# Raw Bass kernel for masked 16-head attention feeding a quantised gated FFN, software-pipelined over five engines with hand-placed semaphores

A Trainium2 kernel in raw Bass, reviewed for correctness before it was run.

## The reference

~~~python
import numpy as np
import jax
import jax.numpy as jnp
def _softmax(x, axis=-1):
    return jax.nn.softmax(x, axis=axis)
def _gelu(x):
    return jax.nn.gelu(x, approximate=True)
def _silu(x):
    return jax.nn.silu(x)
def _sigmoid(x):
    return jax.nn.sigmoid(x)
def _layernorm(x, axis=-1, eps=1e-05):
    m = jnp.mean(x, axis=axis, keepdims=True)
    v = jnp.var(x, axis=axis, keepdims=True)
    return (x - m) / jnp.sqrt(v + eps)
def _scatter_add(tgt, idx, src, axis=0):
    return tgt.at[idx].add(src)
def _segment_sum(src, seg, n):
    return jax.ops.segment_sum(src, seg, n)
kernel_name = 'mk_adaln_ffn_d1_seqx_r8_3888e0'
def setup_inputs(seed: int=0):
    np.random.seed(seed)
    _w = jnp.asarray
    def _rec_inputs():
        import jax
        import jax.numpy as jnp
        _rk = jax.random.key(seed)
        x = 7.22e-05 + 1 * jax.random.normal(jax.random.fold_in(_rk, 1), (8, 128, 256), jnp.float32)
        _lenS = 128 - jax.random.randint(jax.random.fold_in(_rk, 7), (8,), 0, max(1, 128 // 4) + 1, jnp.int32)
        _lenS2 = 128 - jax.random.randint(jax.random.fold_in(_rk, 8), (8,), 0, max(1, 128 // 4) + 1, jnp.int32)
        cond_2048 = jax.random.bernoulli(jax.random.fold_in(_rk, 11), 0.8975, (8, 256)).astype(jnp.float32)
        return (x, cond_2048)
    x, cond_2048 = _rec_inputs()
    def _L0_cond_setup():
        import jax, jax.numpy as jnp
        import numpy as np
        import math
        D_MODEL = 128
        NUM_HEAD = 16
        NEG_INF = -1e+30
        key = jax.random.key(seed)
        k_x, k_m, k_q, k_k, k_v = jax.random.split(key, 5)
        B, C, T = (4, D_MODEL, 256)
        x = jax.random.normal(k_x, (B, C, T), dtype=jnp.float32)
        mask = (jax.random.uniform(k_m, (B, T)) < 0.9).astype(jnp.float32)
        limit = math.sqrt(6.0 / (C + C))
        Wq = jax.random.uniform(k_q, (C, C), minval=-limit, maxval=limit, dtype=jnp.float32)
        Wk = jax.random.uniform(k_k, (C, C), minval=-limit, maxval=limit, dtype=jnp.float32)
        Wv = jax.random.uniform(k_v, (C, C), minval=-limit, maxval=limit, dtype=jnp.float32)
        b = jnp.zeros((1,), dtype=jnp.float32)
        return {'x': x, 'mask': mask, 'Wq': Wq, 'Wk': Wk, 'Wv': Wv, 'b': b}
    _L0_cond_all = _L0_cond_setup()
    _L0_cond_in = {k: v for k, v in _L0_cond_all.items() if k in ('Wq', 'Wk', 'Wv', 'b')}
    del _L0_cond_all
    def _L0_ffn_setup():
        import jax, jax.numpy as jnp
        import numpy as np
        EPS = 1e-05
        RMS_EPS = 1e-06
        def activation_quant(x, num_bits=8):
            qn = -2 ** (num_bits - 1)
            qp = 2 ** (num_bits - 1) - 1
            xf = x.astype(jnp.float32)
            s = qp / jnp.clip(jnp.max(jnp.abs(xf), axis=-1, keepdims=True), EPS, None)
            return (jnp.clip(jnp.round(xf * s), qn, qp) / s).astype(x.dtype)
        def weight_quant(w):
            wf = w.astype(jnp.float32)
            s = 1.0 / jnp.clip(jnp.mean(jnp.abs(wf)), EPS, None)
            return (jnp.clip(jnp.round(wf * s), -1.0, 1.0) / s).astype(w.dtype)
        def bit_linear(x, w):
            qx = x + jax.lax.stop_gradient(activation_quant(x) - x)
            qw = w + jax.lax.stop_gradient(weight_quant(w) - w)
            return jnp.einsum('bsh,oh->bso', qx, qw)
        def rms_norm(x, weight, eps=RMS_EPS):
            xf = x.astype(jnp.float32)
            var = jnp.mean(xf * xf, axis=-1, keepdims=True)
            return weight * (xf * jax.lax.rsqrt(var + eps)).astype(x.dtype)
        key = jax.random.key(seed)
        k1, k2, k3, k4 = jax.random.split(key, 4)
        B, S, H, I = (2, 256, 256, 1024)
        scale = 1.0 / np.sqrt(H)
        return {'x': jax.random.normal(k1, (B, S, H), dtype=jnp.float32), 'w_gate': jax.random.normal(k2, (I, H), dtype=jnp.float32) * scale, 'w_up': jax.random.normal(k3, (I, H), dtype=jnp.float32) * scale, 'w_down': jax.random.normal(k4, (H, I), dtype=jnp.float32) * (1.0 / np.sqrt(I)), 'ln_weight': jnp.ones((I,), dtype=jnp.float32)}
    _L0_ffn_all = _L0_ffn_setup()
    _L0_ffn_in = {k: v for k, v in _L0_ffn_all.items() if k in ('w_gate', 'w_up', 'w_down', 'ln_weight')}
    del _L0_ffn_all
    return {'x': x, 'cond_2048': cond_2048, 'L0_cond_Wq': _L0_cond_in['Wq'], 'L0_cond_Wk': _L0_cond_in['Wk'], 'L0_cond_Wv': _L0_cond_in['Wv'], 'L0_cond_b': _L0_cond_in['b'], 'L0_ffn_w_gate': _L0_ffn_in['w_gate'], 'L0_ffn_w_up': _L0_ffn_in['w_up'], 'L0_ffn_w_down': _L0_ffn_in['w_down'], 'L0_ffn_ln_weight': _L0_ffn_in['ln_weight']}
def reference(x, cond_2048, L0_cond_Wq, L0_cond_Wk, L0_cond_Wv, L0_cond_b, L0_ffn_w_gate, L0_ffn_w_up, L0_ffn_w_down, L0_ffn_ln_weight):
    import jax
    import jax.numpy as jnp
    def _L0_cond_ref(x, mask, Wq, Wk, Wv, b):
        import jax, jax.numpy as jnp
        import numpy as np
        import math
        D_MODEL = 128
        NUM_HEAD = 16
        NEG_INF = -1e+30
        B, C, T = x.shape
        H = NUM_HEAD
        Dh = C // H
        def proj(W):
            y = jnp.einsum('oc,bct->bto', W, x)
            return y.reshape(B, T, H, Dh).transpose(0, 2, 1, 3)
        Q, K, V = (proj(Wq), proj(Wk), proj(Wv))
        att = jnp.einsum('bhqd,bhkd->bhqk', Q, K) * (1.0 / math.sqrt(Dh))
        att = att + b[0]
        m = mask[:, None, None, :]
        att = att * m + (1.0 - m) * NEG_INF
        att = jax.nn.softmax(att, axis=-1)
        y = jnp.einsum('bhqk,bhkd->bhqd', att, V)
        y = y.transpose(0, 2, 1, 3).reshape(B, T, C)
        return y.transpose(0, 2, 1)
    def _L0_ffn_ref(x, w_gate, w_up, w_down, ln_weight):
        import jax, jax.numpy as jnp
        import numpy as np
        EPS = 1e-05
        RMS_EPS = 1e-06
        def activation_quant(x, num_bits=8):
            qn = -2 ** (num_bits - 1)
            qp = 2 ** (num_bits - 1) - 1
            xf = x.astype(jnp.float32)
            s = qp / jnp.clip(jnp.max(jnp.abs(xf), axis=-1, keepdims=True), EPS, None)
            return (jnp.clip(jnp.round(xf * s), qn, qp) / s).astype(x.dtype)
        def weight_quant(w):
            wf = w.astype(jnp.float32)
            s = 1.0 / jnp.clip(jnp.mean(jnp.abs(wf)), EPS, None)
            return (jnp.clip(jnp.round(wf * s), -1.0, 1.0) / s).astype(w.dtype)
        def bit_linear(x, w):
            qx = x + jax.lax.stop_gradient(activation_quant(x) - x)
            qw = w + jax.lax.stop_gradient(weight_quant(w) - w)
            return jnp.einsum('bsh,oh->bso', qx, qw)
        def rms_norm(x, weight, eps=RMS_EPS):
            xf = x.astype(jnp.float32)
            var = jnp.mean(xf * xf, axis=-1, keepdims=True)
            return weight * (xf * jax.lax.rsqrt(var + eps)).astype(x.dtype)
        h = jax.nn.silu(bit_linear(x, w_gate)) * bit_linear(x, w_up)
        h = rms_norm(h, ln_weight)
        return bit_linear(h, w_down)
    x = x + _L0_ffn_ref(_L0_cond_ref(x, cond_2048, L0_cond_Wq, L0_cond_Wk, L0_cond_Wv, L0_cond_b), L0_ffn_w_gate, L0_ffn_w_up, L0_ffn_w_down, L0_ffn_ln_weight)
    return x
_drawn_inputs = setup_inputs
def setup_inputs(seed=0):
    import zlib
    import numpy as np
    out = dict(_drawn_inputs(seed))
    spreads = {'L0_ffn_ln_weight': (1.0, 0.2)}
    factors = {}
    for name, (base, spread) in spreads.items():
        noise = np.random.default_rng([zlib.crc32(name.encode()), seed]).standard_normal(out[name].shape)
        drawn = base * np.exp(spread * noise) if base else spread * noise
        out[name] = jnp.asarray(drawn.astype(out[name].dtype))
    for name, factor in factors.items():
        out[name] = (out[name] * factor).astype(out[name].dtype)
    return out
~~~

## The kernel

A first version; none has passed the check yet.

The kernel computes the whole layer on one core: QKV projections, masked softmax attention, 8-bit activation and ternary weight quantisation, the gated FFN with RMS norm, and the residual. Scores run in bf16 with Q and K split into three parts. The parts are stacked with bias rows and negated-max rows, so that transposed scores come out ready for `Exp`. A loop over `n` and eight slots `k` overlaps the stages of neighbouring batches. One PSUM bank, `misc`, is handed round serially through `misc_free`, and the FFN follows as a second pipeline.

~~~python
import concourse.bass as bass
from concourse import mybir
from contextlib import ExitStack
B, C, T = 8, 128, 256
NH, DH = 16, 8
I = 1024
P = 128
NHP = NH // 2
QT = T // P
SLOTS = 7
SCALE = 1.0 / DH ** 0.5
NEG = 1.0e30
EPS = 1e-5
RMS_EPS = 1e-6
QMAX = 127.0
MAGIC = 12582912.0
NP_RING = 6
def adaln_ffn_kernel(nc, x, cond, wqT, wkT, wvT, att_b, wgT, wuT, wdT, ln_w, out):
    f32 = mybir.dt.float32
    bf16 = mybir.dt.bfloat16
    ALU = mybir.AluOpType
    ACT = mybir.ActivationFunctionType
    AX = mybir.AxisListType
    k_scr = nc.dram_tensor("k_scr", (B, SLOTS, 2, DH, NHP * T), bf16).ap()
    q_scr = nc.dram_tensor("q_scr", (B, SLOTS, 2, DH, NHP * T), bf16).ap()
    ctx = ExitStack()
    with ctx:
        def sb(name, shape, dt):
            return ctx.enter_context(nc.sbuf_tensor(name, shape, dt))
        def pb(name, shape, dt):
            return ctx.enter_context(nc.psum_tensor(name, shape, dt))
        def sem(name):
            return ctx.enter_context(nc.semaphore(name))
        x_sb = sb("x_sb", [P, B, T], f32)
        mask_bc = sb("mask_bc", [P, B, T], f32)
        mask8 = sb("mask8", [B, T], f32)
        b8 = sb("b8", [B, 1], f32)
        bias_t = sb("bias_t", [B, 4, T], f32)
        bias_parts = sb("bias_parts", [B, 3, T], bf16)
        ones8 = sb("ones8", [B, 1, T], bf16)
        zeros8 = sb("zeros8", [B, 1, T], bf16)
        wqk_sb = sb("wqk_sb", [P, 2, C], f32)
        wv_sb = sb("wv_sb", [P, C], f32)
        ident_f = sb("ident_f", [P, P], f32)
        ident_b = sb("ident_b", [P, P], bf16)
        ones_f = sb("ones_f", [P, P], f32)
        qk_f = sb("qk_f", [P, 2, T], f32)
        qk_r = sb("qk_r", [P, 2, T], f32)
        parts = sb("parts", [P, 2, 2, 3, T], bf16)
        k_st = [sb(f"k_st{r}", [P, NHP, T], bf16) for r in range(3)]
        q_bd = [sb(f"q_bd{r}", [P, 2, NHP, T], bf16) for r in range(3)]
        v_pad = [sb(f"v_pad{r}", [P, QT, NH, 32], f32) for r in range(3)]
        maxes = sb("maxes", [P, 2, 2, 16], f32)
        nm_t = sb("nm_t", [P, 2, 16], f32)
        nm_parts = sb("nm_parts", [P, QT, 2, 3, 4], bf16)
        nm_rows = sb("nm_rows", [24, 2, QT * P], bf16)
        probs = sb("probs", [P, NP_RING, 2, T], f32)
        y_raw = sb("y_raw", [P, 2, T], f32)
        y_rec = sb("y_rec", [P, 4, 4, 2], f32)
        y_n = sb("y_n", [P, QT, C], f32)
        y_amax = sb("y_amax", [P, B], f32)
        y_step = sb("y_step", [P, B], f32)
        y_qs = sb("y_qs", [P, B], f32)
        y_m = sb("y_m", [P, T], f32)
        y_q = sb("y_q", [P, T], bf16)
        ffn_x = sb("ffn_x", [P, QT, B, C], bf16)
        w_f = sb("w_f", [P, 3, 2048], f32)
        w_q = sb("w_q", [P, 3, 2048], bf16)
        w_junk = sb("w_junk", [P, 2048], f32)
        w_abs = sb("w_abs", [P, 3], f32)
        w_mean = sb("w_mean", [P, 3], f32)
        w_inv = sb("w_inv", [P, 3], f32)
        ln_bc = sb("ln_bc", [P, I], f32)
        g_scale = sb("g_scale", [P, B], f32)
        u_scale = sb("u_scale", [P, B], f32)
        u_sq = sb("u_sq", [P, B], f32)
        silu_g = sb("silu_g", [P, 2, 512], f32)
        hid = sb("hid", [P, 2, 2, 512], f32)
        hid_sq = sb("hid_sq", [P, 512], f32)
        h_ssq = sb("h_ssq", [P, B, 2], f32)
        hw = sb("hw", [P, 2, I], f32)
        h_amax = sb("h_amax", [P, B], f32)
        h_ms = sb("h_ms", [P, B], f32)
        half_neg = sb("half_neg", [P, 1], f32)
        rms_eps = sb("rms_eps", [P, 1], f32)
        h_kr = sb("h_kr", [P, B], f32)
        h_rs = sb("h_rs", [P, B], f32)
        h_ikr = sb("h_ikr", [P, B], f32)
        h_lim = sb("h_lim", [P, B], f32)
        h_qs = sb("h_qs", [P, B], f32)
        h_os = sb("h_os", [P, B], f32)
        h_m = sb("h_m", [P, I], f32)
        h_q = sb("h_q", [P, 2, I], bf16)
        h_T = sb("h_T", [P, 2, 8, P], bf16)
        o_sb = sb("o_sb", [P, 2, T], f32)
        bank = [pb(f"bank{n}", [P, 512], f32) for n in range(4, 8)]
        s_ps = pb("s_ps", [P, 2, 2, 2, T], f32)
        t_ps = [bank[0], bank[1]]
        y_ps = bank[2]
        misc = bank[3]
        misc_b = misc[:, :].bitcast(bf16)
        consts_in = sem("consts_in")
        x_in = sem("x_in")
        x_in2 = sem("x_in2")
        w_in = sem("w_in")
        mask_in = sem("mask_in")
        const_rows = sem("const_rows")
        scr_in = [sem(f"scr_in{r}") for r in range(2)]
        stack_in = [sem(f"stack_in{r}") for r in range(3)]
        nm_in = [sem(f"nm_in{r}") for r in range(2)]
        out_done = sem("out_done")
        zeroed = sem("zeroed")
        ident_ready = sem("ident_ready")
        bias_step = sem("bias_step")
        small_const = sem("small_const")
        abs_done = sem("abs_done")
        wsum_ready = sem("wsum_ready")
        wscale_step = sem("wscale_step")
        wq_step = sem("wq_step")
        qk_ready = sem("qk_ready")
        qk_copied = sem("qk_copied")
        k_masked = sem("k_masked")
        hi_ready = sem("hi_ready")
        parts_step = sem("parts_step")
        v_ready = sem("v_ready")
        v_padded = sem("v_padded")
        s_ready = sem("s_ready")
        s_maxed = sem("s_maxed")
        nm_step = sem("nm_step")
        nmT_ready = sem("nmT_ready")
        nm_rows_ready = sem("nm_rows_ready")
        t_ready = sem("t_ready")
        exp_done = sem("exp_done")
        pv_done = sem("pv_done")
        y_raw_ready = sem("y_raw_ready")
        yT_ready = sem("yT_ready")
        yn_step = sem("yn_step")
        ync_ready = sem("ync_ready")
        yq_scale = sem("yq_scale")
        ym_ready = sem("ym_ready")
        yq_ready = sem("yq_ready")
        yqT_ready = sem("yqT_ready")
        ffn_x_ready = sem("ffn_x_ready")
        misc_free = sem("misc_free")
        scales_ready = sem("scales_ready")
        gu_ready = sem("gu_ready")
        silu_done = sem("silu_done")
        hid_done = sem("hid_done")
        sq_done = sem("sq_done")
        hw_done = sem("hw_done")
        amax_done = sem("amax_done")
        amax_step = sem("amax_step")
        hs_dve = sem("hs_dve")
        hs_pool = sem("hs_pool")
        hm_done = sem("hm_done")
        hq_done = sem("hq_done")
        hT_ready = sem("hT_ready")
        hT_copied = sem("hT_copied")
        down_ready = sem("down_ready")
        o_ready = sem("o_ready")
        FIRST, LAST = -3, B + 1
        def has(b):
            return 0 <= b < B
        block = ctx.enter_context(nc.Block())
        @block.sync
        def _(sp):
            sp.dma_start(mask8[:, :], cond).then_inc(mask_in, 16)
            sp.dma_start(b8[:, :], att_b.partition_broadcast(B)).then_inc(mask_in, 16)
            sp.dma_start(wqk_sb[:, 0, :], wqT).then_inc(consts_in, 16)
            sp.dma_start(wqk_sb[:, 1, :], wkT).then_inc(consts_in, 16)
            sp.dma_start(x_sb[:, 0:4, :], x[0:4].rearrange("b c t -> c b t")).then_inc(x_in, 16)
            sp.dma_start(mask_bc[:, :, :].rearrange("p b t -> p (b t)"),
                         cond.rearrange("b t -> (b t)").partition_broadcast(P)).then_inc(consts_in, 16)
            sp.dma_start(wv_sb[:, :], wvT).then_inc(consts_in, 16)
            sp.wait_ge(small_const, 2)
            sp.wait_ge(bias_step, 8)
            for i in range(2):
                for part in range(3):
                    sp.dma_start(k_scr[:, SLOTS - 1, i, part].rearrange("b (h t) -> b h t", t=T),
                                 bias_parts[:, part:part + 1, :].to_broadcast([B, NHP, T])).then_inc(const_rows, 16)
                for scr, r0, r1, src in ((k_scr, 3, 6, ones8), (k_scr, 6, 8, zeros8),
                                         (q_scr, 0, 3, ones8), (q_scr, 3, 8, zeros8)):
                    sp.dma_start(scr[:, SLOTS - 1, i, r0:r1].rearrange("b r (h t) -> b (r h) t", t=T),
                                 src[:, :, :].to_broadcast([B, (r1 - r0) * NHP, T])).then_inc(const_rows, 16)
            def load_stacks(b):
                sp.wait_ge(scr_in[b % 2], 96 * (b // 2 + 1))
                if b == 0:
                    sp.wait_ge(const_rows, 14 * 16)
                    sp.wait_ge(zeroed, 9)
                if b >= 3:
                    sp.wait_ge(t_ready, 16 * (b - 2))
                for i in range(2):
                    sp.dma_start(q_bd[b % 3][64 * i:64 * i + 8 * SLOTS, i].rearrange("p h t -> p (h t)"),
                                 q_scr[b, :, i]).then_inc(stack_in[b % 3], 16)
                    sp.dma_start(k_st[b % 3][64 * i:64 * i + 8 * SLOTS].rearrange("p h t -> p (h t)"),
                                 k_scr[b, :, i]).then_inc(stack_in[b % 3], 16)
            def load_max_rows(b, tau):
                g = 2 * b + tau
                sp.wait_ge(nm_rows_ready, g + 1)
                for i in range(2):
                    sp.dma_start(q_bd[b % 3][64 * i + 51:64 * i + 54, i, 4 * tau:4 * tau + 4, :],
                                 nm_rows[12 * i:12 * i + 12, g % 2, :]).then_inc(nm_in[g % 2], 16)
            def store_parts(b):
                sp.wait_ge(parts_step, 3 * (b + 1))
                for scr, side in ((q_scr, 0), (k_scr, 1)):
                    src = parts[:, b % 2, side]
                    if side == 0:
                        lots = ((0, 3, src[:, 0:1, :].to_broadcast([P, 3, T])),
                                (3, 5, src[:, 1:2, :].to_broadcast([P, 2, T])), (5, 6, src[:, 2:3, :]))
                    else:
                        lots = ((0, 3, src[:, 0:3, :]), (3, 5, src[:, 0:2, :]), (5, 6, src[:, 0:1, :]))
                    for s0, s1, rows in lots:
                        sp.dma_start(scr[b, s0:s1].rearrange("s i d (h t) -> (i d h) s t", t=T), rows)\
                          .then_inc(scr_in[b % 2], 16)
            for n in range(FIRST, LAST + 1):
                if has(n + 2):
                    load_stacks(n + 2)
                if has(n):
                    load_max_rows(n, 1)
                if has(n + 1):
                    load_max_rows(n + 1, 0)
                if has(n + 3):
                    store_parts(n + 3)
            for b in range(B):
                sp.wait_ge(o_ready, b + 1)
                sp.dma_start(out[b], o_sb[:, b % 2, :]).then_inc(out_done, 16)
            sp.wait_ge(out_done, 16 * B)
        @block.gpsimd
        def _(pool):
            pool.dma_start(x_sb[:, 4:8, :], x[4:8].rearrange("b c t -> c b t")).then_inc(x_in2, 16)
            pool.dma_start(w_f[:, 0, :].rearrange("p (a n) -> p a n", a=2),
                           wgT.rearrange("(a p) n -> p a n", p=P)).then_inc(w_in, 16)
            pool.dma_start(w_f[:, 1, :].rearrange("p (a n) -> p a n", a=2),
                           wuT.rearrange("(a p) n -> p a n", p=P)).then_inc(w_in, 16)
            pool.dma_start(w_f[:, 2, :].rearrange("p (a n) -> p a n", a=8),
                           wdT.rearrange("(a p) n -> p a n", p=P)).then_inc(w_in, 16)
            pool.dma_start(ln_bc[:, :], ln_w.partition_broadcast(P)).then_inc(w_in, 16)
            pool.memset(ones8[:, :, :], 1.0).then_inc(small_const, 1)
            pool.memset(zeros8[:, :, :], 0.0).then_inc(small_const, 1)
            pool.memset(ones_f[:, :], 1.0).then_inc(small_const, 1)
            pool.memset(half_neg[:, :], -0.5).then_inc(small_const, 1)
            pool.memset(rms_eps[:, :], RMS_EPS).then_inc(small_const, 1)
            pool.memset(ident_f[:, :], 0.0).then_inc(ident_ready, 1)
            pool.memset(ident_b[:, :], 0.0).then_inc(ident_ready, 1)
            pool.wait_ge(ident_ready, 2)
            for m in (ident_f, ident_b):
                pool.affine_select(out=m[:, :], in_=m[:, :], compare_op=ALU.not_equal, fill=1.0,
                                   base=0, pattern=[[-1, P]], channel_multiplier=1).then_inc(ident_ready, 1)
            for r in range(3):
                pool.memset(k_st[r][:, :, :].bitcast(f32), 0.0).then_inc(zeroed, 1)
                pool.memset(v_pad[r][:, :, :, :], 0.0).then_inc(zeroed, 1)
            def negate_maxes(b, tau):
                g = 2 * b + tau
                m = maxes[:, b % 2, tau, :].rearrange("p (a h) -> p a h", h=4)
                part = [nm_parts[:, :, :, k, :].rearrange("p q i h -> p (q i) h") for k in range(3)]
                r = [nm_t[:, k, :].rearrange("p (a h) -> p a h", h=4) for k in range(2)]
                pool.wait_ge(s_maxed, 8 * b + 4 * tau + 4)
                if g:
                    pool.wait_ge(nmT_ready, g)
                pool.tensor_scalar(part[0], m, -1.0, None, ALU.mult).then_inc(nm_step, 1)
                pool.wait_ge(nm_step, 5 * g + 1)
                pool.tensor_tensor(r[0], m, part[0], ALU.add).then_inc(nm_step, 1)
                pool.wait_ge(nm_step, 5 * g + 2)
                pool.tensor_scalar(part[1], r[0], -1.0, None, ALU.mult).then_inc(nm_step, 1)
                pool.wait_ge(nm_step, 5 * g + 3)
                pool.tensor_tensor(r[1], r[0], part[1], ALU.add).then_inc(nm_step, 1)
                pool.wait_ge(nm_step, 5 * g + 4)
                pool.tensor_scalar(part[2], r[1], -1.0, None, ALU.mult).then_inc(nm_step, 1)
            def round_y(b):
                pool.wait_ge(ym_ready, b + 1)
                if b:
                    pool.wait_ge(yqT_ready, b)
                pool.tensor_scalar(y_q[:, :], y_m[:, :], MAGIC, None, ALU.subtract).then_inc(yq_ready, 1)
            def split_parts(b):
                lot = parts[:, b % 2]
                pool.wait_ge(hi_ready, b + 1)
                if b:
                    pool.wait_ge(parts_step, 3 * b)
                pool.tensor_tensor(qk_r[:, :, :], qk_f[:, :, :], lot[:, :, 0, :], ALU.subtract).then_inc(parts_step, 1)
                pool.wait_ge(parts_step, 3 * b + 1)
                pool.tensor_copy(lot[:, :, 1, :], qk_r[:, :, :]).then_inc(parts_step, 1)
                pool.wait_ge(parts_step, 3 * b + 2)
                pool.tensor_tensor(lot[:, :, 2, :], qk_r[:, :, :], lot[:, :, 1, :], ALU.subtract)\
                    .then_inc(parts_step, 1)
            def quantize_weights(step):
                m, k = divmod(step, 3)
                if k == 0:
                    pool.wait_ge(wscale_step, 2)
                    pool.wait_ge(abs_done, 3)
                    pool.tensor_scalar(w_f[:, m, :], w_f[:, m, :], w_inv[:, m:m + 1], 1.0, ALU.mult, ALU.min)\
                        .then_inc(wq_step, 1)
                elif k == 1:
                    pool.wait_ge(wq_step, step)
                    pool.tensor_scalar(w_f[:, m, :], w_f[:, m, :], -1.0, MAGIC, ALU.max, ALU.add).then_inc(wq_step, 1)
                else:
                    pool.wait_ge(wq_step, step)
                    pool.tensor_scalar(w_q[:, m, :], w_f[:, m, :], MAGIC, None, ALU.subtract).then_inc(wq_step, 1)
            for n in range(FIRST, LAST + 1):
                if has(n):
                    negate_maxes(n, 1)
                if has(n - 2):
                    round_y(n - 2)
                if has(n + 1):
                    negate_maxes(n + 1, 0)
                if has(n + 3):
                    b = n + 3
                    pool.wait_ge(qk_copied, b + 1)
                    if b == 0:
                        pool.wait_ge(consts_in, 64)
                    pool.tensor_tensor(qk_f[:, 1, :], qk_f[:, 1, :], mask_bc[:, b, :], ALU.mult).then_inc(k_masked, 1)
                if 0 <= n < 9:
                    quantize_weights(n)
                if has(n + 3):
                    split_parts(n + 3)
            pool.wait_ge(w_in, 64)
            def hidden_weighted(u):
                b, f = divmod(u, 2)
                pool.wait_ge(hid_done, u + 1)
                if b >= 2:
                    pool.wait_ge(hm_done, b - 1)
                pool.tensor_tensor(hw[:, b % 2, 512 * f:512 * f + 512], hid[:, b % 2, f, :],
                                   ln_bc[:, 512 * f:512 * f + 512], ALU.mult).then_inc(hw_done, 1)
            def hidden_rms(b):
                pool.wait_ge(hs_dve, 4 * b + 2)
                pool.tensor_tensor(h_rs[:, b:b + 1], h_ms[:, b:b + 1], half_neg[:, :], ALU.pow).then_inc(hs_pool, 1)
                pool.wait_ge(hs_pool, 2 * b + 1)
                pool.tensor_tensor(h_kr[:, b:b + 1], h_rs[:, b:b + 1], u_scale[:, b:b + 1], ALU.mult)\
                    .then_inc(hs_pool, 1)
            def hidden_round(b):
                pool.wait_ge(hm_done, b + 1)
                if b >= 2:
                    pool.wait_ge(hT_ready, b - 1)
                pool.tensor_scalar(h_q[:, b % 2, :], h_m[:, :], MAGIC, None, ALU.subtract).then_inc(hq_done, 1)
            for b in range(B + 1):
                if b < B:
                    hidden_weighted(2 * b)
                    hidden_weighted(2 * b + 1)
                    hidden_rms(b)
                if b >= 1:
                    hidden_round(b - 1)
        @block.scalar
        def _(act):
            act.wait_ge(w_in, 64)
            for m in range(3):
                if m:
                    act.wait_ge(abs_done, m)
                act.activation(w_junk[:, :], w_f[:, m, :], ACT.Abs, accum_out=w_abs[:, m:m + 1]).then_inc(abs_done, 1)
            def exponentials(pair):
                for e in range(2):
                    t = 2 * pair + e
                    act.wait_ge(t_ready, t + 1)
                    if t >= NP_RING:
                        act.wait_ge(pv_done, (t - NP_RING) // 2 + 1)
                    act.activation(probs[:, t % NP_RING].rearrange("p i t -> p (i t)"), t_ps[t % 2][:, :],
                                   ACT.Exp, scale=SCALE).then_inc(exp_done, 1)
            def quantize_y(b):
                act.wait_ge(yq_scale, 3 * b + 3)
                if b:
                    act.wait_ge(yq_ready, b)
                act.activation(y_m[:, :], misc[:, 0:T], ACT.Copy, bias=MAGIC, scale=y_qs[:, b:b + 1])\
                    .then_inc(ym_ready, 1)
            for n in range(FIRST, LAST + 1):
                for k in range(8):
                    pair = 8 * n + k - 2
                    if 0 <= pair < 8 * B:
                        exponentials(pair)
                    if k == 0 and has(n - 2):
                        quantize_y(n - 2)
                        act.wait_ge(ym_ready, n - 1)
                        act.sem_inc(misc_free, 1)
                    if k == 1 and has(n + 1):
                        b = n + 1
                        act.wait_ge(v_ready, b + 1)
                        if b == 0:
                            act.wait_ge(zeroed, 9)
                        if b >= 3:
                            act.wait_ge(pv_done, 8 * (b - 2))
                        vv = misc[:, 0:QT * C].rearrange("p (a s d) -> p a s d", s=2, d=DH)
                        dst = v_pad[b % 3][:, :, :, :].rearrange("p k (a s) n -> p (k a) s n", s=2)
                        for s in range(2):
                            last = act.activation(dst[:, :, s, 9 * s:9 * s + DH], vv[:, :, s, :], ACT.Copy)\
                                .then_inc(v_padded, 1)
                        act.wait_ge(v_padded, 2 * b + 2)
                        act.sem_inc(misc_free, 1)
                    if (k == 2 and has(n)) or (k == 6 and has(n + 1)):
                        b, tau = (n, 1) if k == 2 else (n + 1, 0)
                        g = 2 * b + tau
                        act.wait_ge(nmT_ready, g + 1)
                        if g >= 2:
                            act.wait_ge(nm_in[g % 2], 32 * (g // 2))
                        act.activation(nm_rows[:, g % 2, :], misc_b[0:24, 0:QT * P], ACT.Copy)\
                            .then_inc(nm_rows_ready, 1)
                        act.wait_ge(nm_rows_ready, g + 1)
                        act.sem_inc(misc_free, 1)
                    if k == 3 and has(n - 1):
                        act.wait_ge(pv_done, 8 * n)
                        if n - 1:
                            act.wait_ge(yT_ready, n - 1)
                        act.activation(y_raw[:, :, :].rearrange("p a t -> p (a t)"), y_ps[:, :], ACT.Copy)\
                            .then_inc(y_raw_ready, 1)
                    if k == 3 and has(n - 2):
                        act.wait_ge(yqT_ready, n - 1)
                        act.activation(ffn_x[:, :, n - 2, :], misc_b[:, 0:T].rearrange("p (a c) -> p a c", a=QT),
                                       ACT.Copy).then_inc(ffn_x_ready, 1)
                        act.wait_ge(ffn_x_ready, n - 1)
                        act.sem_inc(misc_free, 1)
                    if k == 4 and has(n + 3):
                        b = n + 3
                        act.wait_ge(qk_ready, b + 1)
                        if b:
                            act.wait_ge(parts_step, 3 * b - 2)
                        act.activation(qk_f[:, :, :].rearrange("p a t -> p (a t)"), misc[:, :], ACT.Copy)\
                            .then_inc(qk_copied, 1)
                        act.wait_ge(qk_copied, b + 1)
                        act.sem_inc(misc_free, 1)
                    if k == 6 and has(n + 3):
                        b = n + 3
                        act.wait_ge(k_masked, b + 1)
                        if b >= 2:
                            act.wait_ge(scr_in[b % 2], 96 * (b // 2))
                        act.activation(parts[:, b % 2, :, 0, :], qk_f[:, :, :], ACT.Copy).then_inc(hi_ready, 1)
            def silu_unit(u):
                b, f = divmod(u, 2)
                act.wait_ge(gu_ready, u + 1)
                if u >= 2:
                    act.wait_ge(hid_done, u - 1)
                act.activation(silu_g[:, f, :], s_ps[:, f, 0].rearrange("p a t -> p (a t)"), ACT.Silu,
                               scale=g_scale[:, b:b + 1]).then_inc(silu_done, 1)
            def square_unit(u):
                b, f = divmod(u, 2)
                act.wait_ge(hid_done, u + 1)
                if u:
                    act.wait_ge(sq_done, u)
                act.activation(hid_sq[:, :], hid[:, b % 2, f, :], ACT.Square, accum_out=h_ssq[:, b, f:f + 1])\
                    .then_inc(sq_done, 1)
            act.wait_ge(scales_ready, 3)
            for b in range(B + 1):
                if b < B:
                    silu_unit(2 * b)
                    silu_unit(2 * b + 1)
                if b >= 1:
                    act.wait_ge(hT_ready, b)
                    if b >= 3:
                        act.wait_ge(down_ready, b - 2)
                    act.activation(h_T[:, (b - 1) % 2].rearrange("p a t -> p (a t)"),
                                   t_ps[(b - 1) % 2][:, :].bitcast(bf16), ACT.Copy).then_inc(hT_copied, 1)
                if b < B:
                    square_unit(2 * b)
                    square_unit(2 * b + 1)
        @block.vector
        def _(dve):
            for r in range(3):
                dve.memset(q_bd[r][:, :, :, :].rearrange("p i h t -> p (i h t)").bitcast(f32), 0.0)\
                   .then_inc(zeroed, 1)
            dve.wait_ge(mask_in, 32)
            dve.tensor_scalar(bias_t[:, 0, :], mask8[:, :], 1.0, NEG, ALU.subtract, ALU.mult).then_inc(bias_step, 1)
            dve.wait_ge(bias_step, 1)
            dve.scalar_tensor_tensor(out=bias_t[:, 1, :], in0=mask8[:, :], scalar=b8[:, 0:1], in1=bias_t[:, 0, :],
                                     op0=ALU.mult, op1=ALU.add).then_inc(bias_step, 1)
            dve.wait_ge(bias_step, 2)
            dve.tensor_scalar(bias_t[:, 0, :], bias_t[:, 1, :], 1.0 / SCALE, None, ALU.mult).then_inc(bias_step, 1)
            dve.wait_ge(bias_step, 3)
            dve.tensor_copy(bias_parts[:, 0, :], bias_t[:, 0, :]).then_inc(bias_step, 1)
            dve.wait_ge(bias_step, 4)
            dve.tensor_tensor(bias_t[:, 2, :], bias_t[:, 0, :], bias_parts[:, 0, :], ALU.subtract).then_inc(bias_step, 1)
            dve.wait_ge(bias_step, 5)
            dve.tensor_copy(bias_parts[:, 1, :], bias_t[:, 2, :]).then_inc(bias_step, 1)
            dve.wait_ge(bias_step, 6)
            dve.tensor_tensor(bias_t[:, 3, :], bias_t[:, 2, :], bias_parts[:, 1, :], ALU.subtract).then_inc(bias_step, 1)
            dve.wait_ge(bias_step, 7)
            dve.tensor_copy(bias_parts[:, 2, :], bias_t[:, 3, :]).then_inc(bias_step, 1)
            dve.wait_ge(zeroed, 9)
            for r in range(3):
                ones_at = v_pad[r][:, :, :, :].rearrange("p k (a s) n -> p (k a) s n", s=2)
                for s in range(2):
                    dve.memset(ones_at[:, :, s, 9 * s + DH:9 * s + DH + 1], 1.0).then_inc(small_const, 1)
            dve.wait_ge(wsum_ready, 1)
            dve.tensor_scalar(w_mean[:, :], misc[:, 0:3], 1.0 / (I * T), EPS, ALU.mult, ALU.max).then_inc(wscale_step, 1)
            dve.wait_ge(wscale_step, 1)
            dve.sem_inc(misc_free, 1)
            dve.reciprocal(w_inv[:, :], w_mean[:, :]).then_inc(wscale_step, 1)
            for n in range(FIRST, LAST + 1):
                for k in range(8):
                    if has(n + 1):
                        b = n + 1
                        c = 8 * b + k
                        v, qt = divmod(k, 2)
                        tau, s = divmod(v, 2)
                        dve.wait_ge(s_ready, c + 1)
                        if b >= 2 and k % 4 == 0:
                            dve.wait_ge(nm_step, 5 * (2 * (b - 2) + tau) + 5)
                        dst = maxes[:, b % 2, tau, 8 * qt:8 * qt + 8].rearrange("p (i s e) -> p i s e", s=2, e=2)
                        dve.tensor_reduce(dst[:, :, s, :], s_ps[:, c % 2], AX.X, ALU.max).then_inc(s_maxed, 1)
                    if k == 5 and has(n - 1):
                        b = n - 1
                        y4 = misc[:, :].rearrange("p (a j n) -> p a j n", a=4, n=32)
                        dve.wait_ge(yT_ready, b + 1)
                        if b:
                            dve.wait_ge(ync_ready, b)
                        for s in range(2):
                            dve.reciprocal(y_rec[:, :, :, s], y4[:, :, :, 9 * s + DH]).then_inc(yn_step, 1)
                        dve.wait_ge(yn_step, 4 * b + 2)
                        yo = y_n[:, :, :].rearrange("p q (t j s d) -> p (q t) j s d", j=4, s=2, d=DH)
                        for s in range(2):
                            dve.tensor_tensor(yo[:, :, :, s, :], y4[:, :, :, 9 * s:9 * s + DH],
                                              y_rec[:, :, :, s:s + 1].to_broadcast([P, 4, 4, DH]),
                                              ALU.mult).then_inc(yn_step, 1)
                        dve.wait_ge(yn_step, 4 * b + 4)
                        dve.sem_inc(misc_free, 1)
                    if k == 7 and has(n - 1):
                        b = n - 1
                        dve.wait_ge(ync_ready, b + 1)
                        dve.tensor_reduce(y_amax[:, b:b + 1], misc[:, 0:T], AX.X, ALU.max,
                                          apply_absolute_value=True).then_inc(yq_scale, 1)
                        dve.wait_ge(yq_scale, 3 * b + 1)
                        dve.tensor_scalar(y_step[:, b:b + 1], y_amax[:, b:b + 1], EPS, 1.0 / QMAX,
                                          ALU.max, ALU.mult).then_inc(yq_scale, 1)
                        dve.wait_ge(yq_scale, 3 * b + 2)
                        dve.reciprocal(y_qs[:, b:b + 1], y_step[:, b:b + 1]).then_inc(yq_scale, 1)
            dve.tensor_scalar(g_scale[:, :], y_step[:, :], w_mean[:, 0:1], None, ALU.mult).then_inc(scales_ready, 1)
            dve.tensor_scalar(u_scale[:, :], y_step[:, :], w_mean[:, 1:2], None, ALU.mult).then_inc(scales_ready, 1)
            dve.wait_ge(scales_ready, 2)
            dve.scalar_tensor_tensor(out=u_sq[:, :], in0=u_scale[:, :], scalar=1.0 / I, in1=u_scale[:, :],
                                     op0=ALU.mult, op1=ALU.mult).then_inc(scales_ready, 1)
            dve.wait_ge(scales_ready, 3)
            def gate_times_up(u):
                b, f = divmod(u, 2)
                dve.wait_ge(silu_done, u + 1)
                if b >= 2:
                    dve.wait_ge(hw_done, u - 3)
                    dve.wait_ge(sq_done, u - 3)
                dve.tensor_tensor(hid[:, b % 2, f, :], silu_g[:, f, :], s_ps[:, f, 1].rearrange("p a t -> p (a t)"),
                                  ALU.mult).then_inc(hid_done, 1)
            def quantize_hidden(b):
                c = slice(b, b + 1)
                dve.wait_ge(hw_done, 2 * b + 2)
                dve.tensor_reduce(h_amax[:, c], hw[:, b % 2, :], AX.X, ALU.max, apply_absolute_value=True)\
                   .then_inc(amax_done, 1)
                dve.wait_ge(sq_done, 2 * b + 2)
                dve.tensor_tensor(h_lim[:, c], h_ssq[:, b, 0:1], h_ssq[:, b, 1:2], ALU.add).then_inc(hs_dve, 1)
                dve.wait_ge(hs_dve, 4 * b + 1)
                dve.scalar_tensor_tensor(out=h_ms[:, c], in0=h_lim[:, c], scalar=u_sq[:, c], in1=rms_eps[:, 0:1],
                                         op0=ALU.mult, op1=ALU.add).then_inc(hs_dve, 1)
                dve.wait_ge(hs_pool, 2 * b + 2)
                dve.reciprocal(h_ikr[:, c], h_kr[:, c]).then_inc(hs_dve, 1)
                dve.wait_ge(hs_dve, 4 * b + 3)
                dve.wait_ge(amax_done, b + 1)
                dve.scalar_tensor_tensor(out=h_os[:, c], in0=h_ikr[:, c], scalar=EPS, in1=h_amax[:, c],
                                         op0=ALU.mult, op1=ALU.max).then_inc(hs_dve, 1)
                dve.wait_ge(hs_dve, 4 * b + 4)
                dve.tensor_scalar(h_lim[:, c], h_os[:, c], 1.0 / QMAX, None, ALU.mult).then_inc(amax_step, 1)
                dve.wait_ge(amax_step, 3 * b + 1)
                dve.reciprocal(h_qs[:, c], h_lim[:, c]).then_inc(amax_step, 1)
                dve.wait_ge(amax_step, 3 * b + 2)
                if b:
                    dve.wait_ge(hq_done, b)
                dve.tensor_scalar(h_m[:, :], hw[:, b % 2, :], h_qs[:, c], MAGIC, ALU.mult, ALU.add).then_inc(hm_done, 1)
                dve.tensor_scalar(h_os[:, c], h_lim[:, c], h_kr[:, c], w_mean[:, 2:3], ALU.mult, ALU.mult)\
                   .then_inc(amax_step, 1)
            def add_residual(b):
                dve.wait_ge(down_ready, b + 1)
                dve.wait_ge(amax_step, 3 * b + 3)
                if b >= 2:
                    dve.wait_ge(out_done, 16 * (b - 1))
                dve.scalar_tensor_tensor(out=o_sb[:, b % 2, :], in0=bank[2 + b % 2][:, 0:T], scalar=h_os[:, b:b + 1],
                                         in1=x_sb[:, b, :], op0=ALU.mult, op1=ALU.add).then_inc(o_ready, 1)
            for b in range(B + 2):
                if b < B:
                    gate_times_up(2 * b)
                    gate_times_up(2 * b + 1)
                if 1 <= b <= B:
                    quantize_hidden(b - 1)
                if b >= 2:
                    add_residual(b - 2)
        @block.tensor
        def _(pe):
            held = [0]
            def take_misc():
                if held[0]:
                    pe.wait_ge(misc_free, held[0])
                held[0] += 1
            take_misc()
            pe.wait_ge(small_const, 5)
            pe.wait_ge(abs_done, 3)
            pe.matmul(misc[:, 0:3], ones_f[:, :], w_abs[:, :], start=True, stop=True).then_inc(wsum_ready, 1)
            def project_qk(b):
                take_misc()
                pe.wait_ge(x_in if b < 4 else x_in2, 16)
                if b == 0:
                    pe.wait_ge(consts_in, 64)
                for side in range(2):
                    last = pe.matmul(misc[:, side * T:side * T + T], wqk_sb[:, side, :], x_sb[:, b, :],
                                     start=True, stop=True)
                last.then_inc(qk_ready, 1)
            def project_v(b):
                take_misc()
                for kt in range(QT):
                    last = pe.matmul(misc[:, kt * C:kt * C + C], x_sb[:, b, kt * P:kt * P + P], wv_sb[:, :],
                                     start=True, stop=True)
                last.then_inc(v_ready, 1)
            def scores(b, k, half):
                v, qt = divmod(k, 2)
                c = 8 * b + k
                if half == 0:
                    if k == 0:
                        pe.wait_ge(stack_in[b % 3], 64 * (b // 3 + 1))
                    if c >= 2:
                        pe.wait_ge(s_maxed, c - 1)
                i = half
                for e in range(2):
                    hp = 2 * v + e
                    last = pe.matmul(s_ps[:, c % 2, i, e, :], q_bd[b % 3][:, i, hp, qt * P:qt * P + P],
                                     k_st[b % 3][:, hp, :], start=True, stop=True)
                if half:
                    last.then_inc(s_ready, 1)
            def scores_t(pair, e):
                b, w = divmod(pair, 8)
                v, kt = divmod(w, 2)
                t = 2 * pair + e
                hp = 2 * v + e
                if w % 4 == 0 and e == 0:
                    g = 2 * b + v // 2
                    pe.wait_ge(nm_in[g % 2], 32 * (g // 2 + 1))
                if t >= 2:
                    pe.wait_ge(exp_done, t - 1)
                pe.matmul(t_ps[t % 2][:, :].rearrange("p (i t) -> p i t", i=2), k_st[b % 3][:, hp, kt * P:kt * P + P],
                          q_bd[b % 3][:, :, hp, :], start=True, stop=True).then_inc(t_ready, 1)
            def values(pair):
                b, w = divmod(pair, 8)
                v, kt = divmod(w, 2)
                tau, s = divmod(v, 2)
                pe.wait_ge(exp_done, 2 * pair + 2)
                if w == 0:
                    pe.wait_ge(v_padded, 2 * b + 2)
                    pe.wait_ge(small_const, 11)
                    if b:
                        pe.wait_ge(y_raw_ready, b)
                for e in range(2):
                    for i in range(2):
                        j = 2 * i + e
                        h = 8 * tau + 4 * i + 2 * e + s
                        last = pe.matmul(y_ps[32 * j:32 * j + 32, tau * T:tau * T + T], v_pad[b % 3][:, kt, h, :],
                                         probs[:, (2 * pair + e) % NP_RING, i, :],
                                         start=(s == 0 and kt == 0), stop=(s == 1 and kt == 1))
                last.then_inc(pv_done, 1)
            def transpose_maxes(b, tau):
                g = 2 * b + tau
                take_misc()
                pe.wait_ge(ident_ready, 4)
                pe.wait_ge(nm_step, 5 * g + 5)
                for qt in range(QT):
                    last = pe.transpose(misc_b[0:24, qt * P:qt * P + P],
                                        nm_parts[:, qt].rearrange("p i k h -> p (i k h)"), ident_b[:, :])
                last.then_inc(nmT_ready, 1)
            def y_to_positions(b):
                take_misc()
                pe.wait_ge(y_raw_ready, b + 1)
                for qt in range(QT):
                    for tau in range(2):
                        a = 2 * qt + tau
                        last = pe.transpose(misc[:, a * P:a * P + P], y_raw[:, tau, qt * P:qt * P + P], ident_f[:, :])
                last.then_inc(yT_ready, 1)
            def y_to_channels(b):
                take_misc()
                pe.wait_ge(yn_step, 4 * b + 4)
                for qt in range(QT):
                    last = pe.transpose(misc[:, qt * P:qt * P + P], y_n[:, qt, :], ident_f[:, :])
                last.then_inc(ync_ready, 1)
            def y_ints_to_positions(b):
                take_misc()
                pe.wait_ge(yq_ready, b + 1)
                for tt in range(QT):
                    last = pe.transpose(misc_b[:, tt * P:tt * P + P], y_q[:, tt * P:tt * P + P], ident_b[:, :])
                last.then_inc(yqT_ready, 1)
            for n in range(FIRST, LAST + 1):
                for k in range(8):
                    pair = 8 * n + k - 2
                    ongoing = 0 <= pair < 8 * B
                    if has(n + 1):
                        scores(n + 1, k, 0)
                    if ongoing:
                        scores_t(pair, 0)
                    if 0 <= pair - 1 < 8 * B:
                        values(pair - 1)
                    if has(n + 1):
                        scores(n + 1, k, 1)
                    if ongoing:
                        scores_t(pair, 1)
                    if k == 0 and has(n + 1):
                        project_v(n + 1)
                    if k == 1 and has(n):
                        transpose_maxes(n, 1)
                    if k == 2 and has(n - 2):
                        y_ints_to_positions(n - 2)
                    if k == 3 and has(n + 3):
                        project_qk(n + 3)
                    if k == 4 and has(n - 1):
                        y_to_positions(n - 1)
                    if k == 5 and has(n + 1):
                        transpose_maxes(n + 1, 0)
                    if k == 6 and has(n - 1):
                        y_to_channels(n - 1)
            def gate_and_up(u):
                b, f = divmod(u, 2)
                if u == 0:
                    pe.wait_ge(wq_step, 9)
                    pe.wait_ge(ffn_x_ready, B)
                    pe.wait_ge(s_maxed, 8 * B)
                if u >= 2:
                    pe.wait_ge(hid_done, u - 1)
                for m in range(2):
                    for a in range(QT):
                        last = pe.matmul(s_ps[:, f, m].rearrange("p a t -> p (a t)"), ffn_x[:, a, b, :],
                                         w_q[:, m, a * I + 512 * f:a * I + 512 * f + 512],
                                         start=(a == 0), stop=(a == QT - 1))
                last.then_inc(gu_ready, 1)
            def transpose_hidden(b):
                pe.wait_ge(hq_done, b + 1)
                if b >= 2:
                    pe.wait_ge(hT_copied, b - 1)
                dst = t_ps[b % 2][:, :].bitcast(bf16)
                for c in range(8):
                    last = pe.transpose(dst[:, c * P:c * P + P], h_q[:, b % 2, c * P:c * P + P], ident_b[:, :])
                last.then_inc(hT_ready, 1)
            def down(b):
                pe.wait_ge(hT_copied, b + 1)
                if b >= 2:
                    pe.wait_ge(o_ready, b - 1)
                for c in range(8):
                    last = pe.matmul(bank[2 + b % 2][:, 0:T], h_T[:, b % 2, c, :], w_q[:, 2, c * T:c * T + T],
                                     start=(c == 0), stop=(c == 7))
                last.then_inc(down_ready, 1)
            for b in range(B + 2):
                if b < B:
                    gate_and_up(2 * b)
                    gate_and_up(2 * b + 1)
                if 1 <= b <= B:
                    transpose_hidden(b - 1)
                    down(b - 1)
_INS = ["x", "cond", "wqT", "wkT", "wvT", "att_b", "wgT", "wuT", "wdT", "ln_w"]
def kernel(x, cond_2048, L0_cond_Wq, L0_cond_Wk, L0_cond_Wv, L0_cond_b, L0_ffn_w_gate, L0_ffn_w_up,
           L0_ffn_w_down, L0_ffn_ln_weight):
    import numpy as np
    import concourse.bacc as bacc
    from concourse.bass_utils import run_bass_kernel_spmd as run
    def by_row_order(w):
        w = np.asarray(w).reshape(2, 2, 2, 2, DH, C)
        return np.ascontiguousarray(w.transpose(5, 1, 4, 0, 3, 2).reshape(C, C))
    def t(w):
        return np.ascontiguousarray(np.asarray(w).T)
    given = [np.ascontiguousarray(x), np.ascontiguousarray(cond_2048), by_row_order(L0_cond_Wq),
             by_row_order(L0_cond_Wk), t(L0_cond_Wv), np.ascontiguousarray(L0_cond_b), t(L0_ffn_w_gate),
             t(L0_ffn_w_up), t(L0_ffn_w_down), np.ascontiguousarray(L0_ffn_ln_weight)]
    nc = bacc.Bacc("TRN2", target_bir_lowering=False, num_devices=1)
    arrays, args = {}, []
    for name, a in zip(_INS, given):
        arrays["in_" + name] = a
        args.append(nc.dram_tensor("in_" + name, a.shape, mybir.dt.from_np(a.dtype), kind="ExternalInput").ap())
    out = nc.dram_tensor("out_0", (B, C, T), mybir.dt.float32, kind="ExternalOutput").ap()
    adaln_ffn_kernel(nc, *args, out)
    return run(nc, [arrays], core_ids=[0]).results[0]["out_0"]
~~~

## The check

The check is the build for the chip, then a run in the instruction-level simulator with its race detector on. The run must end, and the outputs must be finite and agree with the reference within bounds. The ways it can end:

A. it passes
B. a data race: two accesses to the same memory (SBUF, PSUM or DRAM) that nothing orders, a PSUM bank conflict among them
C. a semaphore race: a wait that different increments can meet, or an increment or clear that is not ordered with a wait and can change what the wait sees
D. deadlock or hang: instructions wait on each other for ever, whether the build finds the cycle, the simulator stops, or the run times out
E. NaN or inf turns up in an output or on the way
F. wrong values: finite, but they differ from the reference by more than the check allows
G. a read of memory that was never written or still holds another tile's data, or an access out of bounds
H. the build refuses the kernel: no space, an operand or instruction that the hardware rules do not allow, or a check of the builder such as low-precision accumulation
I. the chip stops the program with an error

## The review, before the run

**Space.** SBUF comes to about 195 KB per partition, which fits. PSUM is four single banks plus the four-bank `s_ps`, exactly eight.

**Prologue counts, safe.**
- `consts_in` gets 4×16, `w_in` 4×16, `const_rows` 14×16, `zeroed` 6+3 and `bias_step` 8. Every wait matches.
- `small_const` reaches 5 on gpsimd before vector adds its 6, because vector first waits `zeroed, 9`.

**Scratch and stacks, safe.**
- `store_parts` adds 96 per batch to `scr_in[b % 2]`, and `load_stacks` waits for `96 * (b // 2 + 1)`.
- Reloading `q_bd[b % 3]` waits `t_ready, 16 * (b - 2)`.
- Slot 6 is fully written on both sides. Row order (i, d, h) agrees with `by_row_order`.

**`misc`, safe.** Use j waits `misc_free >= j`, and each free follows its own use. The increments from scalar and vector are therefore ordered through tensor.

**`s_ps`, `t_ps`, `probs`, safe.**
- `scores` waits `s_maxed, c - 1`, and `scores_t` waits `exp_done, t - 1`.
- The ring of six waits `pv_done, pair - 2`.
- Reader and writer are always in different banks.
- Two `start=True` groups share a bank only after the first is complete. The Trainium skill's PSUM page says this clears bits, not data.

**`y_ps`: the place that deserves the least trust.** It has one buffer. `values` for the first pair of batch b waits `y_raw_ready, b`. The scalar engine drains the bank at `k == 3`, after that slot's `exponentials(pair)`.

Work through n = 1, k = 3, where `pair = 8*1 + 3 - 2 = 9`.
- Tensor runs `scores(2, 3, 0)`, then `scores_t(9, 0)` (t = 18, so `t_ready` = 19), then `values(8)`.
- In `values(8)`, `divmod(8, 8)` gives b = 1, w = 0, so tensor executes `pe.wait_ge(y_raw_ready, 1)`. `scores(2, 3, 1)` and `scores_t(9, 1)` come after it in program order.
- Scalar at the same slot runs `exponentials(9)` first. For e = 0 it has `t_ready` 19. For e = 1, t = 19, it waits `t_ready >= 20`.
- The twentieth increment is `scores_t(9, 1)`, which sits behind tensor's wait.
- The first `y_raw_ready` increment is the copy at `k == 3 and has(n - 1)`. It sits behind scalar's wait and is issued nowhere else. At n = 0, `has(-1)` is false.

Each engine waits for an instruction queued behind the other's wait. The copy's own condition, `pv_done >= 8`, was already met by `values(7)` at k = 2, so only the order inside the slot closes the cycle. Vector then stops at `s_ready >= 20`, and gpsimd and sync follow.

**Does anything stop earlier?** The slots from n = -3 to (1, 2) were traced. The prologue, `project_qk(0..3)`, `project_v(0..2)`, `transpose_maxes` for g = 0 to 3 and pairs 0 to 8 all find their producers earlier. No unordered access or unwritten read was found up to there.

**Build risks.**
- `load_stacks` copies [7, 8, 2048] into [56, 2048], and `load_max_rows` copies [12, 256] into [3, 4, 256]. Element counts and order agree, but a strict shape check would refuse them.
- `ALU.pow` in a gpsimd `tensor_tensor` is a smaller risk.

**Later fault, behind the hang.** `add_residual` waits `out_done, 16 * (b - 1)` while the next batch's store may be in flight on the same semaphore. The Trainium skill's DMA: Bandwidth & Descriptors page says increments of two transfers in flight can mix and satisfy such a wait. It would matter only in the FFN phase.

**Numerics, sound by reading.** The masked bias of about -2.8e30 is finite, the six part products keep fp32-like accuracy, and the `MAGIC` rounding is half-to-even.

Chances: A 3%, B 2%, C 3%, D 82%, E 1%, F 1%, G 1%, H 6%, I 1%.

Forecast: D

## The result

The version deadlocked.

~~~text
DeadlockException: Deadlock detected!
simulate(): machine quiescent with 28 timeline(s) still parked — deadlock:
  core 0 I-139: parked on SemWait { wait: SyncWait { sync_type: semaphore, id: 133, ant_name: Some("nm_rows_ready"), wait_mode: sem_ge_imm, wait_value: Some(5), wait_reg: None }, receive_overhead_ns: 0 }
  core 0 I-1514: parked on SemWait { wait: SyncWait { sync_type: semaphore, id: 129, ant_name: Some("s_ready"), wait_mode: sem_ge_imm, wait_value: Some(20), wait_reg: None }, receive_overhead_ns: 7 }
  core 0 I-1516: parked on DeviceAcquire { device: Engine { engine: DVE, component: WAIT_STAGE }, role: OTHER, parts: DeviceParts { mask: 65535, mode: 0 } }
  core 0 I-2210: parked on DeviceAcquire { device: Engine { engine: PE, component: WAIT_STAGE }, role: OTHER, parts: DeviceParts { mask: 65535, mode: 0 } }
  core 0 I-2210: parked on SemWait { wait: SyncWait { sync_type: semaphore, id: 137, ant_name: Some("y_raw_ready"), wait_mode: sem_ge_imm, wait_value: Some(1), wait_reg: None }, receive_overhead_ns: 29 }
  core 0 I-2211: parked on DeviceAcquire { device: Engine { engine: PE, component: WAIT_STAGE }, role: OTHER, parts: DeviceParts { mask: 65535, mode: 0 } }
  core 0 I-2212: parked on DeviceAcquire { device: Engine { engine: PE, component: WAIT_STAGE }, role: OTHER, parts: DeviceParts { mask: 65535, mode: 0 } }
  core 0 I-2213: parked on DeviceAcquire { device: Engine { engine: PE, component: WAIT_STAGE }, role: OTHER, parts: DeviceParts { mask: 65535, mode: 0 } }
  core 0 I-2214: parked on DeviceAcquire { device: Engine { engine: PE, component: WAIT_STAGE }, role: OTHER, parts: DeviceParts { mask: 65535, mode: 0 } }
  core 0 I-2215: parked on DeviceAcquire { device: Engine { engine: PE, component: WAIT_STAGE }, role: OTHER, parts: DeviceParts { mask: 65535, mode: 0 } }
  core 0 I-2217: parked on DeviceAcquire { device: Engine { engine: PE, component: WAIT_STAGE }, role: OTHER, parts: DeviceParts { mask: 65535, mode: 0 } }
  core 0 I-2219: parked on DeviceAcquire { device: Engine { engine: PE, component: WAIT_STAGE }, role: OTHER, parts: DeviceParts { mask: 65535, mode: 0 } }
  core 0 I-353: parked on SemWait { wait: SyncWait { sync_type: semaphore, id: 130, ant_name: Some("s_maxed"), wait_mode: sem_ge_imm, wait_value: Some(20), wait_reg: None }, receive_overhead_ns: 8 }
  core 0 I-783: parked on SemWait { wait: SyncWait { sync_type: semaphore, id: 134, ant_name: Some("t_ready"), wait_mode: sem_ge_imm, wait_value: Some(20), wait_reg: None }, receive_overhead_ns: 4 }
  Core 0: PE waits for ACT, ACT waits for PE.
[cut]
~~~

## The repair

A later version passed the same check. Against the failing version:

~~~diff
--- before.py
+++ after.py
@@ -108,7 +108,7 @@
         scr_in = [sem(f"scr_in{r}") for r in range(2)]
         stack_in = [sem(f"stack_in{r}") for r in range(3)]
         nm_in = [sem(f"nm_in{r}") for r in range(2)]
-        out_done = sem("out_done")
+        out_done = [sem(f"out_done{r}") for r in range(2)]
         zeroed = sem("zeroed")
         ident_ready = sem("ident_ready")
         bias_step = sem("bias_step")
@@ -223,8 +223,9 @@
                     store_parts(n + 3)
             for b in range(B):
                 sp.wait_ge(o_ready, b + 1)
-                sp.dma_start(out[b], o_sb[:, b % 2, :]).then_inc(out_done, 16)
-            sp.wait_ge(out_done, 16 * B)
+                sp.dma_start(out[b], o_sb[:, b % 2, :]).then_inc(out_done[b % 2], 16)
+            for r in range(2):
+                sp.wait_ge(out_done[r], 16 * (B // 2))
         @block.gpsimd
         def _(pool):
             pool.dma_start(x_sb[:, 4:8, :], x[4:8].rearrange("b c t -> c b t")).then_inc(x_in2, 16)
@@ -335,8 +336,8 @@
                 if b < B:
                     hidden_weighted(2 * b)
                     hidden_weighted(2 * b + 1)
-                    hidden_rms(b)
                 if b >= 1:
+                    hidden_rms(b - 1)
                     hidden_round(b - 1)
         @block.scalar
         def _(act):
@@ -362,6 +363,12 @@
             for n in range(FIRST, LAST + 1):
                 for k in range(8):
                     pair = 8 * n + k - 2
+                    if k == 3 and has(n - 1):
+                        act.wait_ge(pv_done, 8 * n)
+                        if n - 1:
+                            act.wait_ge(yT_ready, n - 1)
+                        act.activation(y_raw[:, :, :].rearrange("p a t -> p (a t)"), y_ps[:, :], ACT.Copy)\
+                            .then_inc(y_raw_ready, 1)
                     if 0 <= pair < 8 * B:
                         exponentials(pair)
                     if k == 0 and has(n - 2):
@@ -392,12 +399,6 @@
                             .then_inc(nm_rows_ready, 1)
                         act.wait_ge(nm_rows_ready, g + 1)
                         act.sem_inc(misc_free, 1)
-                    if k == 3 and has(n - 1):
-                        act.wait_ge(pv_done, 8 * n)
-                        if n - 1:
-                            act.wait_ge(yT_ready, n - 1)
-                        act.activation(y_raw[:, :, :].rearrange("p a t -> p (a t)"), y_ps[:, :], ACT.Copy)\
-                            .then_inc(y_raw_ready, 1)
                     if k == 3 and has(n - 2):
                         act.wait_ge(yqT_ready, n - 1)
                         act.activation(ffn_x[:, :, n - 2, :], misc_b[:, 0:T].rearrange("p (a c) -> p a c", a=QT),
@@ -561,7 +562,7 @@
                 dve.wait_ge(down_ready, b + 1)
                 dve.wait_ge(amax_step, 3 * b + 3)
                 if b >= 2:
-                    dve.wait_ge(out_done, 16 * (b - 1))
+                    dve.wait_ge(out_done[b % 2], 16 * (b // 2))
                 dve.scalar_tensor_tensor(out=o_sb[:, b % 2, :], in0=bank[2 + b % 2][:, 0:T], scalar=h_os[:, b:b + 1],
                                          in1=x_sb[:, b, :], op0=ALU.mult, op1=ALU.add).then_inc(o_ready, 1)
             for b in range(B + 2):
~~~

## Which parts matter

Each of these was run through the same check:

- only the part of the repair at lines 338 to 340 (from `hidden_rms(b)`) of the failing version: deadlocked, as before
- only the part of the repair at lines 395 to 400 (from `if k == 3 and has(n - 1):`) of the failing version: deadlocked, as before
- the repair without its part at lines 338 to 340 (from `hidden_rms(b)`) of the failing version: deadlocked, as before
- the repair without its part at lines 365 to 365 (from `if 0 <= pair < 8 * B:`) of the failing version: deadlocked, as before

## Why

**The fault.** On the scalar engine, the copy that frees `y_ps` stands behind an exponential whose scores tensor issues only after that copy. Take n = 1, k = 3, where `pair` is 9.

- Tensor code order: `scores(2, 3, 0)`, `scores_t(9, 0)`, `values(8)`, `scores(2, 3, 1)`, `scores_t(9, 1)`.
- `values(8)` has b = 1 and w = 0, so it waits with `pe.wait_ge(y_raw_ready, b)` for value 1.
- Scalar code order: `exponentials(9)`, then the block `if k == 3 and has(n - 1):` that holds the first increment of `y_raw_ready`.
- In `exponentials(9)`, e = 1 gives t = 19, so scalar waits for `t_ready` 20. That increment belongs to `scores_t(9, 1)`, which is behind tensor's wait.

The message shows both sides: `y_raw_ready` parked at 1 and `t_ready` at 20, summed up as "PE waits for ACT, ACT waits for PE."

The other waits follow from it:
- Vector reaches c = 19 and needs `s_ready` 20, from `scores(2, 3, 1)`.
- Gpsimd, in `negate_maxes(2, 0)`, needs `s_maxed` 20.
- Sync, in `load_max_rows(2, 0)`, needs `nm_rows_ready` 5.

**The repair of this cycle.** The copy moves ahead of `exponentials(pair)` in the same slot. Its wait, `pv_done` 8, is met by `values(7)` at k = 2, so nothing it needs lies behind tensor's wait. The order itself is corrected; no check is silenced.

The move shows in the diff as an insertion and a deletion. Taking only the deletion, or the whole repair without the insertion, leaves no copy at all. `y_raw_ready` then never rises, and both runs deadlocked.

**A second cycle in the FFN.** The repair without its `hidden_rms` part also deadlocked, so that part is needed too. Code order gives the cycle; the message of that run is not printed.

- Gpsimd at b = 1 runs `hidden_weighted(2)`, `hidden_weighted(3)`, `hidden_rms(1)`, then `hidden_round(0)`. `hidden_rms(1)` waits for `hs_dve` 6.
- That count comes from `quantize_hidden(1)`, which vector runs at b = 2, behind `gate_times_up(4)` and its wait for `silu_done` 5.
- `silu_unit(4)` on scalar is behind the b = 1 wait `act.wait_ge(hT_ready, b)`.
- `transpose_hidden(0)` on tensor supplies that, and it waits for `hq_done` 1.
- `hq_done` 1 comes from `hidden_round(0)`, which is behind `hidden_rms(1)`.

The repair calls `hidden_rms(b - 1)` just before `hidden_round(b - 1)`. The RMS step of gpsimd at b = 1 then waits for `hs_dve` 2, from `quantize_hidden(0)`, which vector runs at its own b = 1. This part alone deadlocked, because the attention cycle comes first.

**What has nothing to do with the deadlock.** Splitting `out_done` by parity touches neither cycle. It separates the counts of stores that can be in flight together, the hazard the review described. The repair without the split was not run, so whether the check would have objected to the single semaphore is open.

## On a chip

It would hang on a chip as well: the waits are unsatisfiable in the program order of each engine. This rests on the code and on the Trainium skill's page "Debugging Trainium Hangs", which lists an unsatisfiable set of semaphore waits as a cause of kernel hangs; no chip run is shown.

## The review in hindsight

The forecast and the cause were right. The deciding step was to write out both engines' order for n = 1, k = 3 and place `scores_t(9, 1)` behind `values(8)`, and the copy behind `exponentials(9)`. The tool's `y_raw_ready` 1, `t_ready` 20 and `s_ready` 20 are the review's own numbers.

There is one real flaw. Under "Later fault, behind the hang" the review named only `out_done`. The FFN holds a second deadlock, and the run without the `hidden_rms` part shows that curing the attention cycle is not enough. The slot trace stopped at (1, 2), and the FFN loops got no such trace.

Placing gpsimd's `hidden_rms(b)` before `hidden_round(b - 1)` beside vector's `quantize_hidden(b - 1)` would have shown it. Gpsimd runs the RMS step one trip earlier than vector feeds it, while scalar holds the next trip behind `hT_ready`.

The two build risks it listed did not stop the run, which got as far as the simulator.

## What to carry to other kernels

In a software pipeline with hand-placed semaphores, write each engine's program order for the slot where a single buffer passes from one batch to the next. The instruction that frees the buffer must stand ahead of every wait whose producer is queued behind the taker's wait. After finding one cycle, trace the later phases too: here the FFN held a second one, and curing the attention cycle without it still deadlocked. Check that each helper runs in a trip where its inputs are already due, especially when neighbouring engines lag by a different number of trips.
